# A change to a kernel

A Trainium2 kernel in raw Bass. Each change is traced through the code before it is run; then its result is given, and at the end why.

## The inputs

From the reference program:

~~~python
kernel_name = 'mk_xattn_ffn_d1_seqx_r8_db92a5'
~~~

The reference program's inputs, by name, type and shape:

~~~text
x: float32 [8, 128, 512]
ctx_4096: float32 [8, 128, 512]
L0_xattn_Wq: float32 [512, 4096]
L0_xattn_Wk: float32 [512, 512]
L0_xattn_Wv: float32 [512, 512]
L0_xattn_Wo: float32 [4096, 512]
L0_ffn_weight: float32 [512, 512]
L0_ffn_bias: float32 [512]
L0_ffn_gate_w: float32 [8, 512]
L0_ffn_in_channel_scale: float32 [8, 512]
L0_ffn_out_channel_scale: float32 [8, 512]
~~~

## The kernel

This version passes the check below. Parts that the changes do not touch are left out, as marked.

~~~python
import concourse.bass as bass
from concourse import mybir
from contextlib import ExitStack
HI, LO = 0, 1
TERMS = ((HI, HI), (HI, LO), (LO, HI))
def xattn_ffn(nc, x, ctx, wq, wk, wv, wo, ffn_w, ffn_b, gate_w, in_cs, out_cs, out):
    fp32 = mybir.dt.float32
    f32r = mybir.dt.float32r
    ALU = mybir.AluOpType
    ACT = mybir.ActivationFunctionType
    AX = mybir.AxisListType
    P = 128
    B, T, D = x.shape
    HC = D // P
    HEADS = wq.shape[1] // P
    G = wk.shape[1] // P
    QH = 4
    QUADS = HEADS // G // QH
    KEYS = 2 * T
    KC = KEYS // P
    E = gate_w.shape[0]
    HALF = 4
    NHALF = B // HALF
    UNITS = NHALF * QH
    PRE_UNITS = 2 * B + 2 * G * NHALF
    SCALE = float(P) ** -0.5
    EPS = 1e-5
    OS = 4
    es = ExitStack()
    with es:
        def sb(stack, name, shape, dt=fp32):
            return stack.enter_context(nc.sbuf_tensor(name, shape, dt))
        def sem(name):
            return es.enter_context(nc.semaphore(name))
        k_park = nc.dram_tensor("k_park", (G, P, B, 2, KEYS), fp32).ap()
        v_park = nc.dram_tensor("v_park", (G, P, B, 2, KC, P), fp32).ap()
        xT = sb(es, "xT", [P, 2, HC, B * T], f32r)
        acc = sb(es, "acc", [P, B, D])
# ... lines 39 to 66 left out
        with ExitStack() as att:
# ... lines 68 to 72 left out
            pT = sb(att, "pT", [P, 2, KC, QH, T], f32r)
            oT = sb(att, "oT", [P, 2, QH, T], f32r)
            yT = sb(att, "yT", [P, 2, HC, T])
            oscale = sb(att, "oscale", [P, OS, D])
            gmax = sb(att, "gmax", [P, 1])
            gexp = sb(att, "gexp", [P, E])
            gsum = sb(att, "gsum", [P, 1])
            grec = sb(att, "grec", [P, 1])
            route3 = sb(att, "route3", [P, P])
            routeT = sb(att, "routeT", [P, T], f32r)
        sgnT = wq_pair[:, HI]
        z_buf = raw_b[:, 0:2]
        z_pair = wq_pair[:, LO].rearrange("p (n s) (c t) -> p n s c t", n=2, c=HC)
        bank = [es.enter_context(nc.psum_tensor(f"bank{i}", [P, 512], fp32)) for i in range(8)]
        s_bank, t_bank, proj_bank = bank[0:2], bank[2:4], bank[6:8]
        av_bank, wo_bank = bank[4], bank[5]
        router_bank = [proj_bank[0]] * (B - 2) + t_bank
        oscale_bank = [proj_bank[1]] * (B - 1) + [proj_bank[0]]
        prod_bank = [proj_bank[1]] * (B - 4) + s_bank + [av_bank, wo_bank]
        x_in = [sem(f"x_in{b}") for b in range(B)]
        c_in = [sem(f"c_in{b}") for b in range(B)]
        wv_in = [sem(f"wv_in{c}") for c in range(HC)]
        wk_in, wq_in, wo_in, gate_in, bias_in, scales_in, ffn_in = (
            sem(n) for n in ("wk_in", "wq_in", "wo_in", "gate_in", "bias_in", "scales_in", "ffn_in"))
        k_in = [sem(f"k_in{b}") for b in range(B)]
        v_in = [sem(f"v_in{b}") for b in range(B)]
        v_parked = [sem(f"v_parked{i}") for i in range(2)]
        k_parked = [sem(f"k_parked{i}") for i in range(2)]
        out_stored = sem("out_stored")
        zeroed, const_ready = sem("zeroed"), sem("const_ready")
        scales_hi, scales_ready, route3_zeroed = (
            sem("scales_hi"), sem("scales_ready"), sem("route3_zeroed"))
        wv_hi, wv_lo, wk_hi, wk_lo, wq_hi, wq_lo, wo_hi, wo_lo = (
            sem(n) for n in ("wv_hi", "wv_lo", "wk_hi", "wk_lo", "wq_hi", "wq_lo", "wo_hi", "wo_lo"))
        stats_ready, mv_ready, rstd_ready, rstd_step, y_ready = (
            sem(n) for n in ("stats_ready", "mv_ready", "rstd_ready", "rstd_step", "y_ready"))
        xt_ready, xt_hi, xt_lo, ct_ready, ct_hi, ct_lo = (
            sem(n) for n in ("xt_ready", "xt_hi", "xt_lo", "ct_ready", "ct_hi", "ct_lo"))
        proj_ready, proj_hi, proj_lo = sem("proj_ready"), sem("proj_hi"), sem("proj_lo")
        s_ready, max_ready, exp_ready, rsum_ready, prob_ready, pt_ready, pt_hi, pt_lo = (
            [sem(f"{n}{p}") for p in range(2)]
            for n in ("s_ready", "max_ready", "exp_ready", "rsum_ready", "prob_ready", "pt_ready",
                      "pt_hi", "pt_lo"))
        av_ready, o_hi, o_lo, wo_ready, acc_ready = (
            sem(n) for n in ("av_ready", "o_hi", "o_lo", "wo_ready", "acc_ready"))
        sgn_step, sgn_ready, sgnt_ready, sgnt_copied, gatet_ready, gatet_copied = (
            sem(n) for n in ("sgn_step", "sgn_ready", "sgnt_ready", "sgnt_copied", "gatet_ready",
                             "gatet_copied"))
        yt_ready, yt_copied, logit_ready, gmax_ready, gexp_ready, grec_ready, route_ready = (
            sem(n) for n in ("yt_ready", "yt_copied", "logit_ready", "gmax_ready", "gexp_ready",
                             "grec_ready", "route_ready"))
        routet_ready, routet_copied, iscale_ready, oscale_ready, oscale_copied = (
            sem(n) for n in ("routet_ready", "routet_copied", "iscale_ready", "oscale_ready",
                             "oscale_copied"))
        route_hi = sem("route_hi")
        z_ready, z_hi, z_lo, ffn_ready, scaled_ready, bias_added, out_ready, last_out_ready = (
            sem(n) for n in ("z_ready", "z_hi", "z_lo", "ffn_ready", "scaled_ready", "bias_added",
                             "out_ready", "last_out_ready"))
        block = es.enter_context(nc.Block())
        def count(g, per_quad, qd, k):
            return g * (QUADS * per_quad) + (per_quad * qd + k)
        def following(g, qd):
            return (g, qd + 1) if qd + 1 < QUADS else (g + 1, 0)
        def steps(g, qd, k):
            return g * (QUADS * B) + (B * qd + k + 1)
        def open_loop(engine, *semaphores):
            for s in semaphores:
                engine.sem_inc(s, 1)
        @block.sync
        def _(sp):
            wq_v = wq.rearrange("(c p) n -> p c n", p=P)
            wo_v = wo.rearrange("(h p) n -> p h n", p=P)
            def words(pair):
                return pair.bitcast(fp32)
            def load_x(b):
                sp.dma_start(acc[:, b, :], x[b]).then_inc(x_in[b], 16)
            def load_c(b):
                sp.dma_start(craw[:, b, :], ctx[b]).then_inc(c_in[b], 16)
            def load_wq(g, quad):
                cols = bass.ds(g * (QUADS * QH * P) + quad * QH * P, QH * P)
                sp.dma_start(raw_a[:, :, :], wq_v[:, :, cols]).then_inc(wq_in, 16)
            def load_wo(g, quad):
                heads = bass.ds(g * (QUADS * QH) + quad * QH, QH)
                sp.dma_start(raw_b[:, :, :], wo_v[:, heads, :]).then_inc(wo_in, 16)
            def load_kv(g, b):
                sp.dma_start(words(kg[:, b, :, :]), k_park[bass.ds(g, 1), :, b, :, :].rearrange(
                    "a p s k -> p (a s) k")).then_inc(k_in[b], 16)
                sp.dma_start(words(vg[:, b, :, :, :]), v_park[bass.ds(g, 1), :, b, :, :, :].rearrange(
                    "a p s c k -> p (a s) c k")).then_inc(v_in[b], 16)
# ... lines 162 to 189 left out
            for u in range(G * NHALF):
                g, half = divmod(u, NHALF)
                sp.wait_ge(proj_lo, 2 * B + 2 * u + 2)
                sp.dma_start(k_park[g, :, half * HALF:(half + 1) * HALF].rearrange(
                    "p b s k -> p (b s k)"), words(k_stage[:, u % 2]).rearrange("p b s c k -> p (b s c k)")
                    ).then_inc(k_parked[u % 2], 16)
# ... lines 196 to 201 left out
            def group(g, last):
                for qd in range(QUADS):
                    if last and qd == QUADS - 1:
                        sp.wait_ge(wq_lo, count(g, HC, qd, HC))
                        sp.dma_start(raw_a[:, :, :], ffn_w.rearrange("(c p) n -> p c n", p=P)
                                     ).then_inc(ffn_in, 16)
                        break
                    sp.wait_ge(wq_lo, count(g, HC, qd, HC))
                    load_wq(g, qd + 1)
                    sp.wait_ge(wo_lo, count(g, QH, qd, QH))
                    load_wo(g, qd + 1)
                if not last:
                    qd = QUADS - 1
                    for b in range(B):
                        for p in range(2):
                            sp.wait_ge(s_ready[p], steps(g, qd, b + 1))
                        sp.wait_ge(av_ready, steps(g, qd, b + 1))
                        load_kv(g + 1, b)
            with sp.Fori(0, G - 1) as g:
                group(g, False)
            group(G - 1, True)
            for b in range(B):
                if b < B - 1:
                    sp.wait_ge(out_ready, b + 1)
                else:
                    sp.wait_ge(last_out_ready, 1)
                sp.dma_start(out[b], acc[:, b, :]).then_inc(out_stored, 16)
            sp.wait_ge(out_stored, 16 * B)
        @block.gpsimd
        def _(pool):
            open_loop(pool, *prob_ready)
            pool.memset(ident[:, :], 0.0).then_inc(zeroed, 1)
            pool.memset(neg_half[:, :], -0.5).then_inc(const_ready, 1)
            pool.memset(scales[:, :, :].bitcast(fp32), 0.0).then_inc(zeroed, 1)
            pool.wait_ge(zeroed, 1)
            pool.affine_select(out=ident[:, :], in_=ident[:, :], compare_op=ALU.not_equal, fill=1.0,
                               base=0, pattern=[[-1, P]], channel_multiplier=1
                               ).then_inc(const_ready, 1)
            def split_lo(pair, raw, c, hi_sem, hi_count, lo_sem):
                pool.wait_ge(hi_sem, hi_count)
                nc.gpsimd.tensor_tensor(pair[:, LO, c, :], raw[:, c, :], pair[:, HI, c, :],
                                        ALU.subtract).then_inc(lo_sem, 1)
            def make_rstd(i):
                step = 4 * i
                col = slice(i, i + 1)
                pool.wait_ge(mv_ready, i + 1)
                nc.gpsimd.tensor_scalar(vare[:, col], mv[:, i, 1:2], EPS, None, ALU.add
                                        ).then_inc(rstd_step, 1)
                pool.wait_ge(rstd_step, step + 1)
                nc.gpsimd.tensor_tensor(rstd0[:, col], vare[:, col], neg_half[:, :], ALU.pow
                                        ).then_inc(rstd_step, 1)
                pool.wait_ge(rstd_step, step + 2)
                nc.gpsimd.tensor_tensor(nwt[:, col], rstd0[:, col], rstd0[:, col], ALU.mult
                                        ).then_inc(rstd_step, 1)
                pool.wait_ge(rstd_step, step + 3)
                nc.gpsimd.tensor_tensor(nwt2[:, col], nwt[:, col], vare[:, col], ALU.mult
                                        ).then_inc(rstd_step, 1)
                pool.wait_ge(rstd_step, step + 4)
                nc.gpsimd.tensor_scalar(nwt3[:, col], nwt2[:, col], -0.5, 1.5, ALU.mult, ALU.add
                                        ).then_inc(rstd_ready, 1)
                pool.wait_ge(rstd_ready, 2 * i + 1)
                nc.gpsimd.tensor_tensor(rstd[:, col], rstd0[:, col], nwt3[:, col], ALU.mult
                                        ).then_inc(rstd_ready, 1)
            pool.wait_ge(const_ready, 2)
# ... lines 266 to 271 left out
            def normalise(g, qd, t, p):
                pool.wait_ge(exp_ready[p], steps(g, qd, t + 1))
                pool.wait_ge(rsum_ready[p], steps(g, qd, t + 1))
                nc.gpsimd.tensor_tensor(prob[:, p], prob[:, p],
                                        rsum[:, p].unsqueeze(2).to_broadcast([P, 2, KEYS]),
                                        ALU.mult).then_inc(prob_ready[p], 1)
            def bias_add(b):
                pool.wait_ge(y_ready, B + b + 1)
                nc.gpsimd.tensor_tensor(acc[:, b], acc[:, b], bias_b[:, :], ALU.add
                                        ).then_inc(bias_added, 1)
            def ffn_add(b):
                pool.wait_ge(scaled_ready, b + 1)
                pool.wait_ge(bias_added, b + 1)
                nc.gpsimd.tensor_tensor(acc[:, b], acc[:, b], oscale[:, b % OS], ALU.add
                                        ).then_inc(out_ready, 1)
            def step(g, qd, t):
                if t + 1 < B:
                    for p in range(2):
                        normalise(g, qd, t + 1, p)
                if 1 <= t <= HC:
                    split_lo(wq_pair, raw_a, t - 1, wq_hi, count(g, HC, qd, HC + t), wq_lo)
            def last_quad_step(t):
                g, qd = G - 1, QUADS - 1
                if t + 1 < B:
                    normalise(g, qd, t + 1, 0)
                if t >= 2:
                    bias_add(t - 2)
                if t + 1 < B:
                    normalise(g, qd, t + 1, 1)
                if t >= 1:
                    make_rstd(B + t - 1)
                if 3 <= t < B - 1:
                    ffn_add(t - 3)
            def group(g, last):
                for qd in range(QUADS):
                    for h in range(QH):
                        split_lo(wo_pair, raw_b, h, wo_hi, count(g, QH, qd, h + 1), wo_lo)
                    for p in range(2):
                        normalise(g, qd, 0, p)
                    for t in range(B):
                        if last and qd == QUADS - 1:
                            last_quad_step(t)
                        else:
                            step(g, qd, t)
# ... lines 316 to 326 left out
        def _(act):
            open_loop(act, *exp_ready, *pt_hi, o_hi)
            def copy(dst, src):
                return nc.scalar.activation(dst, src, ACT.Copy)
            def split_hi(pair, raw, c, sem_):
                copy(pair[:, HI, c, :], raw[:, c, :]).then_inc(sem_, 1)
            def xt_half(b):
                act.wait_ge(xt_ready, b + 1)
                copy(xT[:, HI, :, b * T:(b + 1) * T],
                     t_bank[0][:, :].rearrange("p (c t) -> p c t", c=HC)).then_inc(xt_hi, 1)
            def ct_half(b):
                act.wait_ge(ct_ready, b + 1)
                copy(cT[:, HI, :, b * T:(b + 1) * T],
                     t_bank[1][:, :].rearrange("p (c t) -> p c t", c=HC)).then_inc(ct_hi, 1)
# ... lines 341 to 384 left out
            def q_half(g, qd, u):
                half, h = divmod(u, QH)
                act.wait_ge(proj_ready, count(g, UNITS, qd, PRE_UNITS + u + 1))
                act.wait_ge(s_ready[h // 2], steps(g, qd, 0))
                nc.scalar.activation(qT[:, HI, h, half * 512:(half + 1) * 512],
                                     proj_bank[u % 2][:, :], ACT.Copy, scale=SCALE
                                     ).then_inc(proj_hi, 1)
            def exps(g, qd, t, p):
                act.wait_ge(max_ready[p], steps(g, qd, t + 1))
                act.wait_ge(pt_ready[p], steps(g, qd, t))
                for j in range(2):
                    ins = nc.scalar.activation(prob[:, p, j], s_bank[p][:, j * KEYS:(j + 1) * KEYS],
                                               ACT.Exp, bias=nmax[:, p, j:j + 1],
                                               accum_out=esum[:, p, j:j + 1])
                ins.then_inc(exp_ready[p], 1)
            def pt_half(g, qd, t, p):
                act.wait_ge(pt_ready[p], steps(g, qd, t + 1))
                act.wait_ge(av_ready, steps(g, qd, t))
                copy(pT[:, HI, :, 2 * p:2 * p + 2, :],
                     t_bank[p][:, :].rearrange("p (c h t) -> p c h t", c=KC, h=2)
                     ).then_inc(pt_hi[p], 1)
            def o_half(g, qd, t):
                act.wait_ge(av_ready, steps(g, qd, t + 1))
                act.wait_ge(wo_ready, steps(g, qd, t))
                copy(oT[:, HI].rearrange("p h t -> p (h t)"), av_bank[:, :]).then_inc(o_hi, 1)
            def sgn_copy(c):
                act.wait_ge(sgnt_ready, c + 1)
                copy(sgnT[:, c, :], proj_bank[c % 2][:, :]).then_inc(sgnt_copied, 1)
            def routet_copy(b):
                act.wait_ge(routet_ready, b + 1)
                act.wait_ge(oscale_ready, b)
                copy(routeT[:, :], router_bank[b][:, 0:T]).then_inc(routet_copied, 1)
            def oscale_copy(b):
                act.wait_ge(oscale_ready, b + 1)
                if b >= OS:
                    act.wait_ge(out_ready, b - OS + 1)
                copy(oscale[:, b % OS], oscale_bank[b][:, :]).then_inc(oscale_copied, 1)
            def z_half(b):
                act.wait_ge(z_ready, b + 1)
                if b >= 2:
                    act.wait_ge(ffn_ready, b - 1)
                copy(z_pair[:, b % 2, HI], z_buf[:, b % 2].rearrange("p (c t) -> p c t", c=HC)
                     ).then_inc(z_hi, 1)
            def yt_copy(b):
                act.wait_ge(yt_ready, b + 1)
                if b >= 2:
                    act.wait_ge(z_ready, b - 1)
                    act.wait_ge(logit_ready, b - 1)
                copy(yT[:, b % 2], router_bank[b][:, :].rearrange("p (c t) -> p c t", c=HC)
                     ).then_inc(yt_copied, 1)
            def gate_exp(b):
                act.wait_ge(gmax_ready, b + 1)
                nc.scalar.activation(gexp[:, :], router_bank[b][:, 0:E], ACT.Exp, bias=gmax[:, :],
                                     accum_out=gsum[:, :]).then_inc(gexp_ready, 1)
            def step(g, qd, t):
                pt_half(g, qd, t, 0)
                if t + 1 < B:
                    exps(g, qd, t + 1, 0)
                pt_half(g, qd, t, 1)
                if t + 1 < B:
                    exps(g, qd, t + 1, 1)
                if t == 0:
                    q_half(g, qd, UNITS - 1)
                if t == B - 1:
                    q_half(*following(g, qd), 0)
                if 1 <= t <= HC:
                    if t == 1:
                        act.wait_ge(wq_in, 16 * count(g, 1, qd, 2))
                    split_hi(wq_pair, raw_a, t - 1, wq_hi)
                o_half(g, qd, t)
            def last_quad_step(t):
# ... lines 456 to 476 left out
                if t == 0:
                    q_half(g, qd, UNITS - 1)
                if b >= 0 and t + 1 < B:
                    routet_copy(b)
                o_half(g, qd, t)
                if b >= 0 and t + 1 < B:
                    oscale_copy(b)
            def group(g, last):
                for qd in range(QUADS):
                    q_half(g, qd, 2)
                    q_half(g, qd, 3)
                    act.wait_ge(wo_in, 16 * count(g, 1, qd, 1))
                    act.wait_ge(wo_ready, steps(g, qd, 0))
                    for h in range(QH):
                        split_hi(wo_pair, raw_b, h, wo_hi)
                    exps(g, qd, 0, 0)
                    q_half(g, qd, 4)
                    exps(g, qd, 0, 1)
                    q_half(g, qd, 5)
                    q_half(g, qd, 6)
                    final = last and qd == QUADS - 1
                    for t in range(B):
                        if final:
                            last_quad_step(t)
                        else:
                            step(g, qd, t)
                    if not final:
                        q_half(*following(g, qd), 1)
            q_half(0, 0, 0)
            q_half(0, 0, 1)
            with act.Fori(0, G - 1) as g:
                group(g, False)
            group(G - 1, True)
            gate_exp(B - 3)
            routet_copy(B - 3)
            yt_copy(B - 2)
            oscale_copy(B - 3)
            gate_exp(B - 2)
            z_half(B - 3)
            yt_copy(B - 1)
            gate_exp(B - 1)
            routet_copy(B - 2)
            routet_copy(B - 1)
            z_half(B - 2)
            z_half(B - 1)
            oscale_copy(B - 2)
            oscale_copy(B - 1)
        @block.vector
        def _(dve):
            open_loop(dve, *max_ready, *rsum_ready, *pt_lo, o_lo, acc_ready)
            def subtract(dst, a, b):
                return nc.vector.tensor_tensor(dst, a, b, ALU.subtract)
            def layer_stats(i, b):
                nc.vector.bn_stats(stats[:, i % 2], acc[:, b, :]).then_inc(stats_ready, 1)
                dve.wait_ge(stats_ready, i + 1)
                nc.vector.bn_aggr(mv[:, i], stats[:, i % 2]).then_inc(mv_ready, 1)
            def layer_norm(i, b):
                dve.wait_ge(rstd_ready, 2 * i + 2)
                nc.vector.tensor_scalar(y[:, i % 2], acc[:, b, :], mv[:, i, 0:1], rstd[:, i:i + 1],
                                        ALU.subtract, ALU.mult).then_inc(y_ready, 1)
            def xt_rest(b):
                dve.wait_ge(xt_hi, b + 1)
                part = xT[:, :, :, b * T:(b + 1) * T]
                subtract(part[:, LO], t_bank[0][:, :].rearrange("p (c t) -> p c t", c=HC),
                         part[:, HI]).then_inc(xt_lo, 1)
            def ct_rest(b):
                dve.wait_ge(ct_hi, b + 1)
                part = cT[:, :, :, b * T:(b + 1) * T]
                subtract(part[:, LO], t_bank[1][:, :].rearrange("p (c t) -> p c t", c=HC),
                         part[:, HI]).then_inc(ct_lo, 1)
            ct_rest(0)
            dve.wait_ge(x_in[0], 16)
            layer_stats(0, 0)
            for c in range(HC):
# ... lines 551 to 554 left out
                dve.wait_ge(wv_hi, c + 1)
                subtract(wv_pair[:, LO, c, :], raw_a[:, c, :], wv_pair[:, HI, c, :]
                         ).then_inc(wv_lo, 1)
            xt_rest(0)
            layer_norm(1, 1)
            for b in range(B):
                for kc in range(KC):
# ... lines 562 to 572 left out
                    subtract(v_stage[:, b % 2, :, LO, kc, :],
                             proj_bank[n % 2][:, :].rearrange("p (g d) -> p g d", g=G),
                             v_stage[:, b % 2, :, HI, kc, :]).then_inc(proj_lo, 1)
            for u in range(G * NHALF):
                if u == 6:
                    dve.wait_ge(scales_hi, 3)
                    subtract(scales[32:32 + E], y[32:32 + E], scales[32:32 + E]).then_inc(scales_ready, 1)
                for kc in range(KC):
                    n = 2 * B + 2 * u + kc
                    dve.wait_ge(proj_hi, n + 1)
                    subtract(k_stage[:, u % 2, :, LO, kc, :],
                             proj_bank[n % 2][:, :].rearrange("p (b t) -> p b t", b=HALF),
                             k_stage[:, u % 2, :, HI, kc, :]).then_inc(proj_lo, 1)
            def q_rest(g, qd, u):
                half, h = divmod(u, QH)
                dve.wait_ge(proj_hi, count(g, UNITS, qd, PRE_UNITS + u + 1))
                cols = slice(half * 512, (half + 1) * 512)
                nc.vector.scalar_tensor_tensor(qT[:, LO, h, cols], proj_bank[u % 2][:, :], SCALE,
                                               qT[:, HI, h, cols], ALU.mult, ALU.subtract
                                               ).then_inc(proj_lo, 1)
            def row_max(g, qd, t, p):
                dve.wait_ge(s_ready[p], steps(g, qd, t + 1))
                nc.vector.tensor_reduce(nmax[:, p], s_bank[p][:, :].rearrange(
                    "p (h k) -> p h k", h=2), AX.X, ALU.max, negate=True).then_inc(max_ready[p], 1)
            def row_recip(g, qd, t, p):
                dve.wait_ge(exp_ready[p], steps(g, qd, t + 1))
                dve.wait_ge(prob_ready[p], steps(g, qd, t))
                nc.vector.reciprocal(rsum[:, p], esum[:, p]).then_inc(rsum_ready[p], 1)
            def pt_rest(g, qd, t, p):
                dve.wait_ge(pt_hi[p], steps(g, qd, t + 1))
                part = pT[:, :, :, 2 * p:2 * p + 2, :]
                subtract(part[:, LO], t_bank[p][:, :].rearrange("p (c h t) -> p c h t", c=KC, h=2),
                         part[:, HI]).then_inc(pt_lo[p], 1)
            def accumulate(g, qd, t):
                dve.wait_ge(wo_ready, steps(g, qd, t + 1))
                nc.vector.tensor_tensor(acc[:, t], wo_bank[:, :], acc[:, t], ALU.add
                                        ).then_inc(acc_ready, 1)
            def o_rest(g, qd, t):
                dve.wait_ge(o_hi, steps(g, qd, t + 1))
                subtract(oT[:, LO].rearrange("p h t -> p (h t)"), av_bank[:, :],
                         oT[:, HI].rearrange("p h t -> p (h t)")).then_inc(o_lo, 1)
            def sgn(c):
                if c == 0:
                    dve.wait_ge(ffn_in, 16)
                    dve.wait_ge(scales_ready, 1)
                else:
                    dve.wait_ge(sgn_ready, c)
                nc.vector.tensor_scalar(y[:, 0], raw_a[:, c], 0.0, None, ALU.is_lt
                                        ).then_inc(sgn_step, 1)
                dve.wait_ge(sgn_step, c + 1)
                nc.vector.scalar_tensor_tensor(raw_a[:, c], raw_a[:, c], 0.0, y[:, 0],
                                               ALU.is_gt, ALU.subtract).then_inc(sgn_ready, 1)
            def ffn_stats(b):
                dve.wait_ge(acc_ready, steps(G - 1, QUADS - 1, b + 1))
                layer_stats(B + b, b)
            def ffn_norm(b):
                if b >= 2:
                    dve.wait_ge(yt_ready, b - 1)
                layer_norm(B + b, b)
            def z_make(b):
                dve.wait_ge(iscale_ready, b + 1)
                if b == 0:
                    dve.wait_ge(wo_lo, count(G - 1, QH, QUADS - 1, QH))
                elif b >= 2:
                    dve.wait_ge(z_lo, b - 1)
                nc.vector.tensor_tensor(z_buf[:, b % 2], router_bank[b][:, :],
                                        yT[:, b % 2].rearrange("p c t -> p (c t)"), ALU.mult
                                        ).then_inc(z_ready, 1)
            def z_rest(b):
                dve.wait_ge(z_hi, b + 1)
                subtract(z_pair[:, b % 2, LO], z_buf[:, b % 2].rearrange("p (c t) -> p c t", c=HC),
                         z_pair[:, b % 2, HI]).then_inc(z_lo, 1)
            def gate_max(b):
                dve.wait_ge(logit_ready, b + 1)
                if b >= 1:
                    dve.wait_ge(gexp_ready, b)
                nc.vector.tensor_reduce(gmax[:, :], router_bank[b][:, 0:E], AX.X, ALU.max, negate=True
                                        ).then_inc(gmax_ready, 1)
            def gate_route(b):
                dve.wait_ge(gexp_ready, b + 1)
                nc.vector.reciprocal(grec[:, :], gsum[:, :]).then_inc(grec_ready, 1)
                dve.wait_ge(grec_ready, b + 1)
                if b >= 1:
                    dve.wait_ge(routet_ready, b)
                blocks = route3[:, :].bitcast(f32r).rearrange("p (r e) -> p r e", r=4)
                nc.vector.tensor_scalar(blocks[:, 0:2, 0:E],
                                        gexp[:, :].unsqueeze(1).to_broadcast([P, 2, E]),
                                        grec[:, :], None, ALU.mult).then_inc(route_hi, 1)
                dve.wait_ge(route_hi, b + 1)
                nc.vector.scalar_tensor_tensor(blocks[:, 2, 0:E], gexp[:, :], grec[:, :],
                                               blocks[:, 0, 0:E], ALU.mult, ALU.subtract
                                               ).then_inc(route_ready, 1)
            def ffn_scale(b):
                dve.wait_ge(ffn_ready, b + 1)
                dve.wait_ge(oscale_copied, b + 1)
                nc.vector.tensor_tensor(oscale[:, b % OS], prod_bank[b][:, :], oscale[:, b % OS], ALU.mult
                                        ).then_inc(scaled_ready, 1)
            def last_out(b):
                dve.wait_ge(scaled_ready, b + 1)
                dve.wait_ge(bias_added, b + 1)
                nc.vector.tensor_tensor(acc[:, b], acc[:, b], oscale[:, b % OS], ALU.add
                                        ).then_inc(last_out_ready, 1)
            def step(g, qd, t):
                if t + 1 < B:
                    row_max(g, qd, t + 1, 0)
                pt_rest(g, qd, t, 0)
                if t + 1 < B:
                    row_recip(g, qd, t + 1, 0)
                    row_max(g, qd, t + 1, 1)
                pt_rest(g, qd, t, 1)
                if t + 1 < B:
                    row_recip(g, qd, t + 1, 1)
                if t == 0:
                    q_rest(g, qd, UNITS - 1)
                if t == B - 1:
                    q_rest(*following(g, qd), 0)
                if t >= 1:
                    accumulate(g, qd, t - 1)
                o_rest(g, qd, t)
            def last_quad_step(t):
                g, qd, b = G - 1, QUADS - 1, t - 2
                if t + 1 < B:
                    row_max(g, qd, t + 1, 0)
                if b >= 0:
                    ffn_norm(b)
                if b >= 1:
                    z_rest(b - 1)
                pt_rest(g, qd, t, 0)
                if t + 1 < B:
                    row_recip(g, qd, t + 1, 0)
                    if b >= 1:
                        ffn_scale(b - 1)
                    row_max(g, qd, t + 1, 1)
                    if b >= 0:
# ... lines 707 to 716 left out
                o_rest(g, qd, t)
                if b >= 0 and t + 1 < B:
                    z_make(b)
            def group(g, last):
                for qd in range(QUADS):
                    final = last and qd == QUADS - 1
                    q_rest(g, qd, 2)
                    if final:
                        sgn(0)
                    q_rest(g, qd, 3)
                    row_max(g, qd, 0, 0)
                    if final:
                        sgn(1)
                    q_rest(g, qd, 4)
                    row_max(g, qd, 0, 1)
                    row_recip(g, qd, 0, 0)
                    row_recip(g, qd, 0, 1)
                    if final:
                        sgn(2)
                    q_rest(g, qd, 5)
                    if final:
                        sgn(3)
                        dve.wait_ge(route3_zeroed, 1)
                    q_rest(g, qd, 6)
                    for t in range(B):
                        if final:
                            last_quad_step(t)
                        else:
                            step(g, qd, t)
                    if not final:
                        q_rest(*following(g, qd), 1)
                        accumulate(g, qd, B - 1)
            q_rest(0, 0, 0)
            q_rest(0, 0, 1)
            with dve.Fori(0, G - 1) as g:
                group(g, False)
            group(G - 1, True)
            gate_max(B - 3)
            ffn_norm(B - 2)
            gate_route(B - 3)
            accumulate(G - 1, QUADS - 1, B - 1)
            ffn_stats(B - 1)
            z_make(B - 3)
            gate_max(B - 2)
            ffn_norm(B - 1)
            z_rest(B - 3)
            gate_route(B - 2)
            ffn_scale(B - 4)
            gate_max(B - 1)
            gate_route(B - 1)
            ffn_scale(B - 3)
            z_make(B - 2)
            z_make(B - 1)
            z_rest(B - 2)
            z_rest(B - 1)
            ffn_scale(B - 2)
            ffn_scale(B - 1)
            last_out(B - 1)
        @block.tensor
        def _(pe):
            open_loop(pe, *s_ready, *pt_ready, av_ready, wo_ready)
            def product(dst, left, right, chunks, landing=None, ahead={}):
                n = 0
                for i, (a, b) in enumerate(((HI, HI), (LO, HI), (HI, LO))):
                    if i in ahead:
                        ahead[i]()
                    for c in range(chunks):
                        if landing and i != 1:
                            pe.wait_ge(landing[b], c + 1)
                        last = nc.tensor.matmul(dst, left(a, c), right(b, c), start=(n == 0),
                                                stop=(n == 3 * chunks - 1))
                        n += 1
                return last
            def xt_transpose(b):
                pe.wait_ge(y_ready, b + 1)
                pe.wait_ge(xt_lo, b)
                for c in range(HC):
                    last = nc.tensor.transpose(t_bank[0][:, c * T:(c + 1) * T],
                                               y[:, b % 2, c * P:(c + 1) * P], ident[:, :])
                last.then_inc(xt_ready, 1)
            def ct_transpose(b):
                pe.wait_ge(c_in[b], 16)
                pe.wait_ge(ct_lo, b)
                for c in range(HC):
                    last = nc.tensor.transpose(t_bank[1][:, c * T:(c + 1) * T],
                                               craw[:, b, c * P:(c + 1) * P], ident[:, :])
                last.then_inc(ct_ready, 1)
            pe.wait_ge(const_ready, 2)
            ct_transpose(0)
            for b in range(B):
                for kc, (src, lo_sem) in enumerate(((cT, ct_lo), (xT, xt_lo))):
                    n = 2 * b + kc
                    if n == 0:
                        pe.wait_ge(ct_hi, 1)
                    else:
                        pe.wait_ge(lo_sem, b + 1)
                    if n >= 2:
                        pe.wait_ge(proj_lo, n - 1)
                    product(proj_bank[n % 2][:, :],
                            lambda s, c: src[:, s, c, b * T:(b + 1) * T],
                            lambda s, c: wv_pair[:, s, c, :], HC,
                            (wv_hi, wv_lo) if n == 0 else None,
                            {1: lambda: pe.wait_ge(ct_lo, 1), 2: lambda: xt_transpose(0)}
                            if n == 0 else {}
# ... lines 821 to 840 left out
            def q_unit(g, qd, u):
                half, h = divmod(u, QH)
                if u == 0:
                    pe.wait_ge(wq_lo, count(g, HC, qd, HC))
                pe.wait_ge(proj_lo, count(g, UNITS, qd, PRE_UNITS + u - 1))
                product(proj_bank[u % 2][:, :],
                        lambda s, c: wq_pair[:, s, c, h * P:(h + 1) * P],
                        lambda s, c: xT[:, s, c, half * 512:(half + 1) * 512], HC
                        ).then_inc(proj_ready, 1)
            def scores(g, qd, t, p):
                if t % HALF == 0:
                    pe.wait_ge(proj_lo, count(g, UNITS, qd, PRE_UNITS + QH * (t // HALF) + 2 * p + 2))
                if qd == 0 and p == 0:
                    pe.wait_ge(k_in[t], 16 * (g + 1))
                pe.wait_ge(exp_ready[p], steps(g, qd, t))
                for j in range(2):
                    h = 2 * p + j
                    last = product(s_bank[p][:, j * KEYS:(j + 1) * KEYS],
                                   lambda s, c: qT[:, s, h, t * T:(t + 1) * T],
                                   lambda s, c: kg[:, t, s, :], 1)
                last.then_inc(s_ready[p], 1)
            def transposes(g, qd, t, p):
                pe.wait_ge(prob_ready[p], steps(g, qd, t + 1))
                pe.wait_ge(pt_lo[p], steps(g, qd, t))
                for kc in range(KC):
                    for j in range(2):
                        at = (2 * kc + j) * T
                        last = nc.tensor.transpose(t_bank[p][:, at:at + T],
                                                   prob[:, p, j, kc * P:(kc + 1) * P], ident[:, :])
                last.then_inc(pt_ready[p], 1)
# ... lines 871 to 887 left out
            def project_out(g, qd, t, heads):
                if heads[0] == 0:
                    if t == 0:
                        pe.wait_ge(wo_lo, count(g, QH, qd, QH))
                    pe.wait_ge(acc_ready, steps(g, qd, t))
                    pe.wait_ge(o_hi, steps(g, qd, t + 1))
                for s, w in TERMS:
# ... lines 895 to 903 left out
            def sgn_transpose(c):
                pe.wait_ge(sgn_ready, HC)
                if c >= 2:
                    pe.wait_ge(sgnt_copied, c - 1)
                else:
                    pe.wait_ge(proj_lo, count(G - 1, UNITS, QUADS - 1, PRE_UNITS + UNITS))
                for r in range(HC):
                    last = nc.tensor.transpose(proj_bank[c % 2][:, r * P:(r + 1) * P],
                                               raw_a[:, r, c * P:(c + 1) * P], ident[:, :])
                last.then_inc(sgnt_ready, 1)
            def y_transpose(b):
                pe.wait_ge(y_ready, B + b + 1)
                if b == 0:
                    pe.wait_ge(sgnt_copied, HC)
                elif b < B - 2:
                    pe.wait_ge(z_ready, b)
                else:
                    pe.wait_ge(pt_lo[b - (B - 2)], steps(G - 1, QUADS - 1, B))
                for c in range(HC):
                    last = nc.tensor.transpose(router_bank[b][:, c * T:(c + 1) * T],
                                               y[:, b % 2, c * P:(c + 1) * P], ident[:, :])
                last.then_inc(yt_ready, 1)
            def logits(b):
                pe.wait_ge(yt_copied, b + 1)
                for c in range(HC):
                    last = nc.tensor.matmul(router_bank[b][:, 0:E], yT[:, b % 2, c, :],
                                            gateT[:, c, :], start=(c == 0), stop=(c == HC - 1))
                last.then_inc(logit_ready, 1)
            def route_transpose(b):
                pe.wait_ge(route_ready, b + 1)
                nc.tensor.transpose(router_bank[b][:, 0:T], route3[:, :], ident[:, :]
                                    ).then_inc(routet_ready, 1)
            def channel_scales(b):
                pe.wait_ge(routet_copied, b + 1)
                for c in range(HC):
                    last = nc.tensor.matmul(router_bank[b][:, c * T:(c + 1) * T],
                                            scales[:, 0, c * P:(c + 1) * P], routeT[:, :],
                                            start=True, stop=True)
                last.then_inc(iscale_ready, 1)
                if 1 <= b <= B - 4:
                    pe.wait_ge(scaled_ready, b)
                elif B - 4 < b < B - 1:
                    pe.wait_ge(oscale_copied, b)
                elif b == B - 1:
                    pe.wait_ge(z_ready, B - 2)
                nc.tensor.matmul(oscale_bank[b][:, :], routeT[:, :], scales[:, 1, :], start=True,
                                 stop=True).then_inc(oscale_ready, 1)
            def ffn_product(b, parts=(HI, LO)):
                for s in parts:
                    if s == LO:
                        pe.wait_ge(z_lo, b + 1)
                    else:
                        if b < B - 4:
                            pe.wait_ge(oscale_copied, b + 1)
                        elif b < B - 2:
                            pe.wait_ge(exp_ready[b - (B - 4)], steps(G - 1, QUADS - 1, B))
                        elif b == B - 2:
                            pe.wait_ge(o_lo, steps(G - 1, QUADS - 1, B))
                        else:
                            pe.wait_ge(acc_ready, steps(G - 1, QUADS - 1, B))
                        pe.wait_ge(z_hi, b + 1)
                    for c in range(HC):
                        last = nc.tensor.matmul(prod_bank[b][:, :], z_pair[:, b % 2, s, c, :],
                                                sgnT[:, c, :], start=(s == HI and c == 0),
                                                stop=(s == LO and c == HC - 1))
                    if s == LO:
                        last.then_inc(ffn_ready, 1)
            def step(g, qd, t):
                if t + 1 < B:
                    scores(g, qd, t + 1, 0)
                transposes(g, qd, t, 0)
                if 1 <= t < B - 1:
                    project_out(g, qd, t - 1, (0, 1))
                if t + 1 < B:
                    scores(g, qd, t + 1, 1)
                transposes(g, qd, t, 1)
                if t == 0:
                    q_unit(g, qd, UNITS - 1)
                elif t < B - 1:
                    project_out(g, qd, t - 1, (2, 3))
                else:
                    q_unit(*following(g, qd), 0)
                    project_out(g, qd, t - 1, range(QH))
                attend(g, qd, t)
            def last_quad_step(t):
                g, qd, b = G - 1, QUADS - 1, t - 2
                if t + 1 < B:
                    scores(g, qd, t + 1, 0)
# ... lines 992 to 999 left out
                if t == B - 1:
                    project_out(g, qd, t - 1, (2, 3))
                if b >= 1 and t + 1 < B:
                    ffn_product(b - 1, (HI,))
                if b >= 0:
                    y_transpose(b)
                if b >= 1 and t + 1 < B:
                    ffn_product(b - 1, (LO,))
                if t + 1 < B:
                    scores(g, qd, t + 1, 1)
# ... lines 1010 to 1012 left out
                if t == 0:
                    q_unit(g, qd, UNITS - 1)
                elif t + 1 < B:
                    project_out(g, qd, t - 1, (2, 3))
                if t == 1:
                    sgn_transpose(2)
                    sgn_transpose(3)
                if b >= 0 and t + 1 < B:
                    route_transpose(b)
                attend(g, qd, t)
                if b >= 0 and t + 1 < B:
                    channel_scales(b)
            def group(g, last):
                for qd in range(QUADS):
                    q_unit(g, qd, 2)
                    q_unit(g, qd, 3)
                    scores(g, qd, 0, 0)
                    q_unit(g, qd, 4)
                    scores(g, qd, 0, 1)
                    q_unit(g, qd, 5)
                    q_unit(g, qd, 6)
                    final = last and qd == QUADS - 1
                    for t in range(B):
                        if final:
                            last_quad_step(t)
                        else:
                            step(g, qd, t)
                    if not final:
                        q_unit(*following(g, qd), 1)
                        project_out(g, qd, B - 1, range(QH))
            q_unit(0, 0, 0)
            q_unit(0, 0, 1)
            pe.wait_ge(gatet_copied, 1)
            with pe.Fori(0, G - 1) as g:
                group(g, False)
            pe.wait_ge(scales_ready, 1)
            group(G - 1, True)
            logits(B - 3)
            project_out(G - 1, QUADS - 1, B - 1, range(QH))
            route_transpose(B - 3)
            y_transpose(B - 2)
            channel_scales(B - 3)
            logits(B - 2)
            ffn_product(B - 4)
            y_transpose(B - 1)
            ffn_product(B - 3, (HI,))
            logits(B - 1)
            route_transpose(B - 2)
            ffn_product(B - 3, (LO,))
            channel_scales(B - 2)
            route_transpose(B - 1)
            channel_scales(B - 1)
            ffn_product(B - 2)
            ffn_product(B - 1)
_INS = ["x", "ctx_4096", "L0_xattn_Wq", "L0_xattn_Wk", "L0_xattn_Wv", "L0_xattn_Wo", "L0_ffn_weight",
        "L0_ffn_bias", "L0_ffn_gate_w", "L0_ffn_in_channel_scale", "L0_ffn_out_channel_scale"]
def kernel(**inputs):
    import numpy as np
    import concourse.bacc as bacc
    from concourse.bass_utils import run_bass_kernel_spmd
    nc = bacc.Bacc("TRN2", target_bir_lowering=False, num_devices=1)
    arrays, args = {}, []
    for name in _INS:
        a = np.ascontiguousarray(inputs[name])
        arrays[f"in_{name}"] = a
        args.append(nc.dram_tensor(f"in_{name}", a.shape, mybir.dt.from_np(a.dtype),
                                   kind="ExternalInput").ap())
    args.append(nc.dram_tensor("out_y", arrays["in_x"].shape, mybir.dt.float32,
                               kind="ExternalOutput").ap())
    xattn_ffn(nc, *args)
    result = run_bass_kernel_spmd(nc, [arrays], core_ids=[0])
    return result.results[0]["out_y"]
~~~

## The check

Each version is built for the chip and then run in the instruction-level simulator with its race detector on. The run must end, and the outputs must be finite and agree with the reference within bounds. A version can fail by a data race, a semaphore race, a deadlock, NaN or inf, wrong values, a read of memory that it has not written, or a refusal by the build. The simulator fills memory that was never written with NaN and refuses most reads of bytes that still belong to an earlier tile.

## Change 1, to the kernel above

~~~diff
--- before.py
+++ after.py
@@ -133,6 +133,8 @@
             return g * (QUADS * per_quad) + (per_quad * qd + k)
         def following(g, qd):
             return (g, qd + 1) if qd + 1 < QUADS else (g + 1, 0)
+        def out_cols(half):
+            return slice(0, D) if half is None else slice(half * D // 2, (half + 1) * D // 2)
         def steps(g, qd, k):
             return g * (QUADS * B) + (B * qd + k + 1)
         def open_loop(engine, *semaphores):
@@ -220,13 +222,14 @@
             with sp.Fori(0, G - 1) as g:
                 group(g, False)
             group(G - 1, True)
-            for b in range(B):
-                if b < B - 1:
-                    sp.wait_ge(out_ready, b + 1)
-                else:
-                    sp.wait_ge(last_out_ready, 1)
+            for b in range(B - 1):
+                sp.wait_ge(out_ready, b + 1)
                 sp.dma_start(out[b], acc[:, b, :]).then_inc(out_stored, 16)
-            sp.wait_ge(out_stored, 16 * B)
+            for half in range(2):
+                cols = out_cols(half)
+                sp.wait_ge(last_out_ready, half + 1)
+                sp.dma_start(out[B - 1][:, cols], acc[:, B - 1, cols]).then_inc(out_stored, 16)
+            sp.wait_ge(out_stored, 16 * (B + 1))
         @block.gpsimd
         def _(pool):
             open_loop(pool, *prob_ready)
@@ -514,12 +517,12 @@
             gate_exp(B - 2)
             z_half(B - 3)
             yt_copy(B - 1)
+            routet_copy(B - 2)
             gate_exp(B - 1)
-            routet_copy(B - 2)
+            z_half(B - 2)
             routet_copy(B - 1)
-            z_half(B - 2)
+            oscale_copy(B - 2)
             z_half(B - 1)
-            oscale_copy(B - 2)
             oscale_copy(B - 1)
         @block.vector
         def _(dve):
@@ -662,16 +665,19 @@
                 nc.vector.scalar_tensor_tensor(blocks[:, 2, 0:E], gexp[:, :], grec[:, :],
                                                blocks[:, 0, 0:E], ALU.mult, ALU.subtract
                                                ).then_inc(route_ready, 1)
-            def ffn_scale(b):
-                dve.wait_ge(ffn_ready, b + 1)
+            def ffn_scale(b, half=0):
+                cols = out_cols(half if b == B - 1 else None)
+                dve.wait_ge(ffn_ready, b + 1 + half)
                 dve.wait_ge(oscale_copied, b + 1)
-                nc.vector.tensor_tensor(oscale[:, b % OS], prod_bank[b][:, :], oscale[:, b % OS], ALU.mult
+                nc.vector.tensor_tensor(oscale[:, b % OS, cols], prod_bank[b][:, cols],
+                                        oscale[:, b % OS, cols], ALU.mult
                                         ).then_inc(scaled_ready, 1)
-            def last_out(b):
-                dve.wait_ge(scaled_ready, b + 1)
+            def last_out(b, half):
+                cols = out_cols(half)
+                dve.wait_ge(scaled_ready, b + 1 + half)
                 dve.wait_ge(bias_added, b + 1)
-                nc.vector.tensor_tensor(acc[:, b], acc[:, b], oscale[:, b % OS], ALU.add
-                                        ).then_inc(last_out_ready, 1)
+                nc.vector.tensor_tensor(acc[:, b, cols], acc[:, b, cols], oscale[:, b % OS, cols],
+                                        ALU.add).then_inc(last_out_ready, 1)
             def step(g, qd, t):
                 if t + 1 < B:
                     row_max(g, qd, t + 1, 0)
@@ -763,15 +769,16 @@
             gate_route(B - 2)
             ffn_scale(B - 4)
             gate_max(B - 1)
+            z_make(B - 2)
             gate_route(B - 1)
+            z_rest(B - 2)
             ffn_scale(B - 3)
-            z_make(B - 2)
             z_make(B - 1)
-            z_rest(B - 2)
             z_rest(B - 1)
             ffn_scale(B - 2)
-            ffn_scale(B - 1)
-            last_out(B - 1)
+            for half in range(2):
+                ffn_scale(B - 1, half)
+                last_out(B - 1, half)
         @block.tensor
         def _(pe):
             open_loop(pe, *s_ready, *pt_ready, av_ready, wo_ready)
@@ -948,7 +955,8 @@
                     pe.wait_ge(z_ready, B - 2)
                 nc.tensor.matmul(oscale_bank[b][:, :], routeT[:, :], scales[:, 1, :], start=True,
                                  stop=True).then_inc(oscale_ready, 1)
-            def ffn_product(b, parts=(HI, LO)):
+            def ffn_product(b, parts=(HI, LO), half=None):
+                cols = out_cols(half)
                 for s in parts:
                     if s == LO:
                         pe.wait_ge(z_lo, b + 1)
@@ -963,8 +971,8 @@
                             pe.wait_ge(acc_ready, steps(G - 1, QUADS - 1, B))
                         pe.wait_ge(z_hi, b + 1)
                     for c in range(HC):
-                        last = nc.tensor.matmul(prod_bank[b][:, :], z_pair[:, b % 2, s, c, :],
-                                                sgnT[:, c, :], start=(s == HI and c == 0),
+                        last = nc.tensor.matmul(prod_bank[b][:, cols], z_pair[:, b % 2, s, c, :],
+                                                sgnT[:, c, cols], start=(s == HI and c == 0),
                                                 stop=(s == LO and c == HC - 1))
                     if s == LO:
                         last.then_inc(ffn_ready, 1)
@@ -1056,14 +1064,16 @@
             ffn_product(B - 4)
             y_transpose(B - 1)
             ffn_product(B - 3, (HI,))
+            route_transpose(B - 2)
             logits(B - 1)
-            route_transpose(B - 2)
+            channel_scales(B - 2)
             ffn_product(B - 3, (LO,))
-            channel_scales(B - 2)
             route_transpose(B - 1)
+            ffn_product(B - 2, (HI,))
             channel_scales(B - 1)
-            ffn_product(B - 2)
-            ffn_product(B - 1)
+            ffn_product(B - 2, (LO,))
+            for half in range(2):
+                ffn_product(B - 1, half=half)
 _INS = ["x", "ctx_4096", "L0_xattn_Wq", "L0_xattn_Wk", "L0_xattn_Wv", "L0_xattn_Wo", "L0_ffn_weight",
         "L0_ffn_bias", "L0_ffn_gate_w", "L0_ffn_in_channel_scale", "L0_ffn_out_channel_scale"]
 def kernel(**inputs):
~~~

### Trace

**Step 1. The hunks.**
- H1 adds `out_cols(half)`: all of `D` for `None`, else one half.
- H2 (sync) stores the last batch in two halves on `last_out_ready` 1 and 2. The final wait is `16 * (B + 1)`.
- H3 (act tail) reorders `routet_copy`, `gate_exp`, `z_half`, `oscale_copy`. It touches `routeT`, `gexp`, `z_pair`, `oscale`, `router_bank`, `oscale_bank`.
- H4 gives `ffn_scale` and `last_out` a `half`. It touches `prod_bank[b][:, cols]`, `oscale`, `acc`, `ffn_ready`, `scaled_ready`.
- H5 (dve tail) moves `z_make(B-2)` and `z_rest(B-2)` earlier and runs the last batch per half.
- H6 makes the `ffn_product` matmuls write `prod_bank[b][:, cols]` from `sgnT[:, c, cols]`.
- H7 (pe tail) reorders, splits `ffn_product(B-2)` into HI and LO, and runs `ffn_product(B-1)` twice, once per half.

**Step 2. Sizes and banks.** `yt_copy` views a 512-column bank as `(c t)` with `c=HC`, and `T` is 128 (`acc` is `[P, B, D]` loaded from `x[b]`), so `HC = 4` and `D = 512`. `q_unit` reads `xT` in 512-column halves, so `HALF*T = 512`. The name contains `r8`; `B = 8` is taken below. The argument holds in terms of `B`.
- `router_bank[6] = bank[2]`, `router_bank[7] = bank[3]`, `router_bank[5] = bank[6]`.
- `oscale_bank[5], [6] = bank[7]`, `oscale_bank[7] = bank[6]`.
- `prod_bank[4..7] = bank[0], bank[1], bank[4], bank[5]`.

Both halves of batch 7 therefore sit in `bank[5]`: columns 0:256 are bytes 0 to 1023, columns 256:512 are bytes 1024 to 2047 of one 2 KiB bank, on all 128 partitions.

**Step 3. Counts (H2, H4).** `ffn_ready` reaches 7 after batch 6, 8 after half 0, 9 after half 1. `ffn_scale(7, half)` waits `b + 1 + half` = 8, 9. `scaled_ready` gets the same counts and `last_out` waits 8, 9. For `b < 7`, `half` is 0 and `cols` is the full row. `out_stored` gets 7 + 2 = 9 DMAs, 144 = `16 * 9`. The two stores write disjoint DRAM columns, each after its `last_out_ready` value. The counts agree.

**Step 4. Can the new tails deadlock?** Run the three streams from the first changed line.
1. PE `route_transpose(6)` needs `route_ready` 7: DVE `gate_route(6)`, which needs `gate_exp(6)`, earlier on ACT.
2. ACT `routet_copy(6)` needs `routet_ready` 7 and `oscale_ready` 6 (`channel_scales(5)`, earlier on PE). Met.
3. PE `logits(7)` needs `yt_copied` 8, issued before on ACT. DVE `gate_max(7)` follows.
4. PE `channel_scales(6)` needs `routet_copied` 7 and `oscale_copied` 6. Met. DVE `z_make(6)` needs `iscale_ready` 7 and `z_lo` 5. Met.
5. ACT `gate_exp(7)` needs `gmax_ready` 8. PE `ffn_product(5, LO)` needs `z_lo` 6 from `z_rest(5)`, earlier on DVE, giving `ffn_ready` 6.
6. ACT `z_half(6)` needs `z_ready` 7 and `ffn_ready` 5. DVE `gate_route(7)` needs `gexp_ready` 8 and `routet_ready` 7. PE `route_transpose(7)` follows, then `ffn_product(6, HI)` on `z_hi` 7.
7. ACT `routet_copy(7)` needs `routet_ready` 8, `oscale_ready` 7. PE `channel_scales(7)`, DVE `z_make(7)`, ACT `oscale_copy(6)` (`out_ready` 3), `z_half(7)` (`z_ready` 8, `ffn_ready` 6), `oscale_copy(7)` all follow.

No cycle appears. Each counter is still incremented in batch order by one engine, so no wait gains a second way to be met.

**Step 5. Do the reorderings free a buffer too early?**
- `routeT`: `routet_copy(6)` overwrites it after `act.wait_ge(oscale_ready, b)`, the last matmul of `channel_scales(5)`; batch 7 waits 7 likewise.
- `route3`: `gate_route(7)` waits `routet_ready` 7, the transpose that read it.
- `gexp`, `gsum`: `gate_exp(7)` waits `gmax_ready` 8. `gate_max(7)` waited `logit_ready` 8, and `logits(7)` now follows `route_transpose(6)`, which waited `route_ready` 7. The reads of batch 6 are over.
- `z_buf` slot 0: `z_make(6)` waits `z_lo` 5; slot 1: `z_make(7)` waits `z_lo` 6.
- `z_pair` slot 0: `z_half(6)` waits `ffn_ready` 5, the last read by batch 4. `z_rest(6)` waits `z_hi` 7. Slot 1: `z_half(7)` waits `ffn_ready` 6.
- `bank[7]`: `channel_scales(6)` waits `oscale_copied` 6. `bank[6]`: batch 7 waits `z_ready` 6.
- `bank[2]`: `routet_copy(6)` reads it before `channel_scales(6)` writes (`routet_copied` 7), and `z_make(6)` reads after `iscale_ready` 7. `bank[3]` follows the same chain through `gmax_ready`, `gexp_ready`, `route_ready`.

Every reordered pair has its wait.

**Step 6. Open accumulation groups.** Between `ffn_product(5, HI)` and LO (`bank[1]`) the PE writes `bank[2]`, `bank[3]`, `bank[7]`. Between `ffn_product(6, HI)` and LO (`bank[4]`) it writes `bank[3]` and `bank[6]`. No `start=True` lands in an open bank. In `bank[5]`, half 1's `start=True` comes after half 0's group has ended. The Trainium skill, "PSUM — Partial Sum Buffer", states that this flag clears the written-bits of the bank and leaves the data, so half 0's sums stay readable. The operand `sgnT[:, c, cols]` is a contiguous 256-column SBUF slice of bytes written by `sgn_copy`.

**Step 7. Is `bank[5]` used by two engines at once?** The PE runs:

`for half in range(2): ffn_product(B - 1, half=half)`

Half 0 ends with `last.then_inc(ffn_ready, 1)`, making 8. DVE `ffn_scale(7, 0)` waits `ffn_ready` 8 and `oscale_copied` 8, then reads `prod_bank[7][:, 0:256]`.

Half 1 on the PE waits `acc_ready` at `steps(G - 1, QUADS - 1, B)`, `z_hi` 8 and `z_lo` 8. Half 0 already passed all three, so the eight matmuls into `prod_bank[7][:, 256:512]` issue straight away. No PE line waits on `scaled_ready` 8 here, and the DVE read does not wait for `ffn_ready` 9. The read of columns 0:256 and the writes to columns 256:512 are unordered, and the increment that releases the read comes just as those writes begin.

The same skill page states that a TensorE write and a VectorE read on one bank and quadrant collide even at disjoint columns, raising a collision error, and that the guard has to be by bank, not by address. Both accesses span all four quadrants of `bank[5]`. This is a PSUM bank conflict.

**Step 8. Remaining places.** `ffn_scale(7, 1)` writes `oscale` columns 256:512 while the first store reads `acc` columns 0:256, which are different SBUF bytes. `last_out(7, 1)` writes `acc` columns 256:512, disjoint from that store. `attend`, `last_quad_step` and `project_out` are partly left out and untouched by the diff.

**Step 9. Forecast.** Counts agree, no deadlock is found, and the reordered accesses are all guarded. One fault remains, present in the wait structure on every schedule: DVE `ffn_scale(B-1, 0)` reads `bank[5]` unordered against the matmuls of `ffn_product(B-1, half=1)`. The run is expected to stop there with a data race of the PSUM bank kind.

Verdict before the run: it fails with a data race (chance of passing: 10 in 100).

### Result

The version failed with a data race.

~~~text
PsumBankConflict: PSUM bank conflict (core 0): DVE READ(bank5) and the earlier PE WRITE(bank5) both use PSUM bank 5, partitions 0-31, and nothing orders them: the earlier instruction is PE instruction #3852 and engine DVE is only synchronized with PE instructions through #3844.
Prior Instruction I-6075 :  PE Matmult out=[dt.float32@bank5_set+256:[[512, 128], [1, 256]]] in=[dt.float32r@wq_pair_set+1792:[[4096, 128], [1, 256]], dt.float32r@wq_pair_set+3968:[[4096, 128], [1, 128]]] start_tensor_calc=False stop_tensor_calc=True tile_size=(128, 128) tile_position=(0, 0)  update:S[ffn_ready]++1
Current Instruction I-3004 : DVE TensorTensor wait:S[oscale_copied]>=8 out=[dt.float32@oscale_set+1536:[[2048, 128], [1, 256]]] in=[dt.float32@bank5_set:[[512, 128], [1, 256]], dt.float32@oscale_set+1536:[[2048, 128], [1, 256]]] op=AluOpType.mult  update:S[scaled_ready]++1
~~~

## Trying a fix

Step 7 found this fault. The message's DVE I-3004 is `ffn_scale(B - 1, 0)` reading columns 0:256 of bank 5; PE I-6075, #3852, is the last half 1 matmul, at +256. DVE is synchronized only through #3844, half 0's end. Half 1 needs another bank, freed by a wait: bank 0 keeps the overlap.

~~~diff
--- before.py
+++ after.py
@@ -89,5 +89,5 @@
         router_bank = [proj_bank[0]] * (B - 2) + t_bank
         oscale_bank = [proj_bank[1]] * (B - 1) + [proj_bank[0]]
-        prod_bank = [proj_bank[1]] * (B - 4) + s_bank + [av_bank, wo_bank]
+        prod_bank = [proj_bank[1]] * (B - 4) + s_bank + [av_bank, wo_bank, s_bank[0]]
         x_in = [sem(f"x_in{b}") for b in range(B)]
         c_in = [sem(f"c_in{b}") for b in range(B)]
@@ -670,5 +670,5 @@
                 dve.wait_ge(ffn_ready, b + 1 + half)
                 dve.wait_ge(oscale_copied, b + 1)
-                nc.vector.tensor_tensor(oscale[:, b % OS, cols], prod_bank[b][:, cols],
+                nc.vector.tensor_tensor(oscale[:, b % OS, cols], prod_bank[b + half][:, cols],
                                         oscale[:, b % OS, cols], ALU.mult
                                         ).then_inc(scaled_ready, 1)
@@ -957,4 +957,7 @@
                                  stop=True).then_inc(oscale_ready, 1)
             def ffn_product(b, parts=(HI, LO), half=None):
+                dst = prod_bank[b + (half or 0)]
+                if half:
+                    pe.wait_ge(scaled_ready, B - 3)
                 cols = out_cols(half)
                 for s in parts:
@@ -972,5 +975,5 @@
                         pe.wait_ge(z_hi, b + 1)
                     for c in range(HC):
-                        last = nc.tensor.matmul(prod_bank[b][:, cols], z_pair[:, b % 2, s, c, :],
+                        last = nc.tensor.matmul(dst[:, cols], z_pair[:, b % 2, s, c, :],
                                                 sgnT[:, c, cols], start=(s == HI and c == 0),
                                                 stop=(s == LO and c == HC - 1))
~~~

Half 0 stays in bank 5 and half 1 goes to bank 0, so the read and the later matmuls no longer share a bank. The last reader of bank 0 is `ffn_scale(B - 4)`, whose increment makes `scaled_ready` B - 3; the new wait counts exactly it, and DVE reaches it without half 1, so no cycle forms. No PSUM is added. The remaining risk is a second fault in the reordered tails or a left-out use of bank 0, which seems unlikely. Chance of passing: 88 in 100.

The patched version passed the check.

The run confirms that the patched version passes the whole check; it was not run on a chip. The patch cures the fault: bank 5 is no longer written while `ffn_scale(B - 1, 0)` reads it, and half 1 may still overlap that read. It gives up no part of the change. Moving the half and the added wait were not tested apart, so the need for the wait alone is not proven. Another bank is not the only way to order the two: half 1 could stay in bank 5 and wait for `scaled_ready` B, the increment of `ffn_scale(B - 1, 0)`, but that gives up the overlap; it was not run.

## Why change 1 failed

The rule comes from the Trainium skill, "PSUM — Partial Sum Buffer": two engines on one bank and quadrant collide even at disjoint columns, so guard by bank, not by address. By that page a chip raises a collision error and can return wrong reads when the two overlap (not run). Before the change, `ffn_ready` 8 fired on the last matmul into the bank, so nothing was left to overlap the read.

The trace in hindsight. Step 7 decided it, and the patched version's pass bears it out. Step 2 took `B = 8` as given and inferred `D = 512`; the message agrees with both, through the count in its wait, the `oscale` offset 1536 (slot 7 % 4 = 3, times 512) and the 256-column halves. Steps 4 and 5 rested in part on counts reached in left-out lines, such as those of `last_quad_step` and the end of the Pool block; the patched version keeps the same reordered tails, so the simulator accepts those orderings.

To carry over. When a matmul output is split into column halves so that a reader can start on the first, check whether both halves lie in one PSUM bank and quadrant. If they do, a wait must order the read of the first half and the writes of the second, in either direction, or the second half needs another bank whose last reader has finished.
